# A change to a kernel

A Trainium2 kernel in Tile for eight cores. Each change is traced through the code before it is run; then its result is given, and at the end why.

## The inputs

From the reference program:

~~~python
kernel_name = 'mk_pixart_seq_d1_seqx_r4_4d4d7d'
~~~

The reference program's inputs, by name, type and shape, before any split over the cores:

~~~text
x: bfloat16 [4, 1024, 256]
cond_1024: bfloat16 [4, 256]
ctx_768: bfloat16 [4, 77, 192]
L0_xcond_ln1_w: bfloat16 [256]
L0_xcond_ln1_b: bfloat16 [256]
L0_xcond_g1_w: bfloat16 [256, 256]
L0_xcond_g1_b: bfloat16 [256]
L0_xcond_b1_w: bfloat16 [256, 256]
L0_xcond_b1_b: bfloat16 [256]
L0_xcond_ln2_w: bfloat16 [256]
L0_xcond_ln2_b: bfloat16 [256]
L0_xcond_g2_w: bfloat16 [256, 256]
L0_xcond_g2_b: bfloat16 [256]
L0_xcond_b2_w: bfloat16 [256, 256]
L0_xcond_b2_b: bfloat16 [256]
L0_xcond_sa_wq: bfloat16 [256, 1024]
L0_xcond_sa_wkv: bfloat16 [256, 2048]
L0_xcond_sa_wo: bfloat16 [1024, 256]
L0_xcond_sa_bo: bfloat16 [256]
L0_xcond_ca_lnc_w: bfloat16 [192]
L0_xcond_ca_lnc_b: bfloat16 [192]
L0_xcond_ca_wq: bfloat16 [256, 1024]
L0_xcond_ca_wkv: bfloat16 [192, 2048]
L0_xcond_ca_wo: bfloat16 [1024, 256]
L0_xcond_ca_bo: bfloat16 [256]
L0_xcond_ff_w1: bfloat16 [256, 1024]
L0_xcond_ff_b1: bfloat16 [1024]
L0_xcond_ff_w2: bfloat16 [1024, 256]
L0_xcond_ff_b2: bfloat16 [256]
~~~

## The kernel

This version passes the check below. Parts that the changes do not touch are left out, as marked.

~~~python
import contextlib
import ml_dtypes
import numpy as np
import concourse.bass as bass
import concourse.tile as tile
from concourse import mybir
from concourse.replica_groups import get_cc_xor_peer_info
F32 = mybir.dt.float32
BF = mybir.dt.bfloat16
FH = mybir.dt.float16
AF = mybir.ActivationFunctionType
ALU = mybir.AluOpType
PSUM = bass.MemoryType.PSUM
P_ = "L0_xcond_"
NT = 1024
MC = 77
GROUPS = [list(range(8))]
SHIFT = -64.0
def input_shard_spec():
    pair = ("core_a", "core_b")
    return {
        "x": (pair, None, None),
        "cond_1024": (pair, None),
        "ctx_768": (pair, None, None),
        P_ + "sa_wq": (None, "hbm"),
        P_ + "sa_wo": ("hbm", None),
    }
def _tables():
    inv = 1.0 / 10000.0 ** (np.arange(0, 64, 2, dtype=np.float64) / 64)
    ang = np.arange(NT, dtype=np.float64)[:, None] * inv[None, :]
    return np.sin(ang).T, np.cos(ang).T
def _tok_order(t):
    return np.ascontiguousarray(t.reshape(32, 2, 128, 4).transpose(0, 1, 3, 2).reshape(32, 1024))
class Step:
    def __init__(self, fn, pe, posts, deps, acc, S, group, last, late):
        self.late = late
        self.fn, self.pe, self.posts, self.deps = fn, pe, posts, deps
        self.acc, self.S, self.group, self.last = acc, S, group, last
        self.done = False
        self.pe_end = self.ready = 0.0
class Order:
    HOP = 0.12
    def __init__(self):
        self.t = 0.0
        self.free = {"D": 0.0, "A": 0.0, "G": 0.0}
        self.accs = [[0.0], [0.0]]
        self.Ss = [[0.0], [0.0], [0.0]]
        self.n_acc = 2
        self.idle = None
        self.units, self.fill = [], []
        self.log = []
    def add(self, fn, pe=0.0, posts=(), deps=(), acc=0, S=0, group=None, last=True, unit=False, late=False):
        st = Step(fn, pe, [p if isinstance(p, list) else [(p,)] for p in posts], list(deps), acc, S, group, last, late)
        (self.units if unit else self.fill).append(st)
        return st
    def start(self, st):
        t = self.t
        for d in st.deps:
            d, after_pe = d if isinstance(d, tuple) else (d, False)
            if not d.done:
                return None
            t = max(t, (d.pe_end if after_pe else d.ready) + self.HOP)
        for objs, k in ((self.accs, st.acc), (self.Ss, st.S)):
            n = self.n_acc if objs is self.accs else 3
            for o in objs[len(objs) - n:len(objs) - n + k]:
                if o[0] is None:
                    return None
                t = max(t, o[0] + 0.06)
        if st.posts and not st.S:
            t = max(t, min(self.free[alt[0][0]] for alt in st.posts[0]) - 1.2 - st.pe)
        return t
    def emit(self, st, t):
# ... lines 73 to 89 left out
        at = end + self.HOP
        for i, alts in enumerate(st.posts):
# ... lines 92 to 101 left out
            for j, (e, c) in enumerate(alt):
# ... lines 103 to 110 left out
                at += self.HOP
        st.pe_end, st.ready, st.done = end, at, True
        self.log.append((t, end, at))
        st.fn(*[p for p, a in zip(picks, st.posts) if len(a) > 1])
    def run_units(self):
        while self.units or any(st.group and not st.last for st in self.fill):
            self.step(lambda st: not st.late if self.units else bool(st.group))
    def run_rest(self):
        while self.fill:
            self.step(lambda st: True)
    def step(self, ok):
        if self.units:
            t = self.start(self.units[0])
            if t is not None and t <= self.t + 0.2:
                return self.emit(self.units.pop(0), t)
        best = None
        for st in self.fill:
            t = self.start(st) if ok(st) else None
            if t is None:
                continue
            if best is None or t < best[0] - 0.05:
                best = (t, st)
            if t <= self.t + 0.02:
                break
        if self.units:
            t = self.start(self.units[0])
            if t is not None and (best is None or t <= best[0]):
                return self.emit(self.units.pop(0), t)
        assert best is not None, "no step can start"
        self.fill.remove(best[1])
        self.emit(best[1], best[0])
class Chunk:
    def __init__(self, name, t0, n):
        self.name, self.t0, self.n = name, t0, n
        self.nt = n // 128
        self.per = 512 // n
def kernel(tc, ins, outs):
# ... lines 148 to 151 left out
    own0 = h * 512
    par0 = (1 - h) * 512
    sin_np, cos_np = _tables()
    tab_np = np.concatenate([np.tile(_tok_order(cos_np), (4, 1)), np.tile(_tok_order(sin_np), (4, 1))], 0)
    tab_d = nc.inline_tensor(tab_np.astype(np.float16), name="rope_tab")
    ck = np.concatenate([np.tile(cos_np[:, :MC], (4, 1)), np.tile(sin_np[:, :MC], (4, 1))], 1)
# ... lines 158 to 160 left out
    def G(n):
        return ins[P_ + n]
    with contextlib.ExitStack() as st:
        sb = st.enter_context(tc.tile_pool(name="sb", bufs=1))
        wk = st.enter_context(tc.tile_pool(name="wk", bufs=2))
        banks = contextlib.ExitStack()
        ps = banks.enter_context(tc.tile_pool(name="ps", bufs=3, space=PSUM))
        pa = banks.enter_context(tc.tile_pool(name="pa", bufs=2, space=PSUM))
        xt = sb.tile([128, 8, 256], BF, name="xt")
        x3 = ins["x"][0]
        sm = sb.tile([32, 128], BF, name="sm")
        nc.vector.memset(sm[:], 0.0)
        eps = sb.tile([128, 1], F32, name="eps")
        nc.vector.memset(eps[:], 1e-5)
        sm2 = sb.tile([32, 128], BF, name="sm2")
        nc.vector.memset(sm2[:], 0.0)
        gw = {n: sb.tile([128, 2, 256], BF, name=n) for n in ("g1_w", "b1_w", "g2_w", "b2_w")}
        def ld(eng, t, src):
            eng.dma_start(t, src.rearrange("(k p) m -> p k m", p=src.shape[0] // t.shape[1]))
        def ld_row(eng, t, r, k, src, w=128):
            eng.dma_start(t[r:r + k, 0:w], src.rearrange("(a b) -> a b", b=w))
        nc.sync.dma_start(xt[:, 0:4, :], x3[bass.ds(par0, 512), :].rearrange("(p j) d -> p j d", j=4))
        identh = sb.tile([128, 128], FH, name="identh")
        identb = sb.tile([128, 128], BF, name="identb")
# ... lines 185 to 193 left out
        nc.scalar.preload_act_table_set("natural_log_exp_and_others")
        nc.sync.dma_start(xt[:, 4:8, :], x3[bass.ds(own0, 512), :].rearrange("(p j) d -> p j d", j=4))
        wkv = sb.tile([128, 2, 2, 512], BF, name="wkv")
        nc.sync.dma_start(wkv[:, 0, :, :], G("sa_wkv")[:, bass.ds(own0, 512)].rearrange("(k p) m -> p k m", p=128))
        wq = sb.tile([128, 2, 512], BF, name="wq")
        ld(nc.sync, wq[:], G("sa_wq"))
        tab = sb.tile([128, 2, 1024], FH, name="tab", tag="tab")
        td = tab_d[:, :].rearrange("(t p) n -> p t n", p=128)
        nc.sync.dma_start(tab[:, :, 0:512], td[:, :, bass.ds(par0, 512)])
        nc.sync.dma_start(tab[:, :, 512:1024], td[:, :, bass.ds(own0, 512)])
        nc.sync.dma_start(wkv[:, 1, :, :], G("sa_wkv")[:, bass.ds(own0 + 1024, 512)].rearrange("(k p) m -> p k m", p=128))
        ctx = sb.tile([MC, 192], BF, name="ctx")
        nc.sync.dma_start(ctx[:], ins["ctx_768"][0])
        ckt = sb.tile([128, 2, MC], F32, name="ckt")
        nc.sync.dma_start(ckt[:], ck_d[:, :].rearrange("p (t n) -> p t n", t=2))
        cwkv = sb.tile([128, 4096], BF, name="cwkv", tag="cwkv")[0:96, :].rearrange("p (k m) -> p k m", k=2)
        ld(nc.sync, cwkv, G("ca_wkv"))
        wo = sb.tile([128, 4, 256], BF, name="wo")
        ld(nc.sync, wo[:], G("sa_wo"))
        ld(nc.sync, gw["g2_w"][:], G("g2_w"))
        ld(nc.sync, gw["b2_w"][:], G("b2_w"))
        cwq = sb.tile([128, 2, 1024], BF, name="cwq")
        ld(nc.sync, cwq[:], G("ca_wq"))
        cwo = sb.tile([128, 8, 256], BF, name="cwo")
        ld(nc.sync, cwo[:], G("ca_wo"))
        w1 = sb.tile([128, 2, 1024], BF, name="w1")
        ld(nc.sync, w1[:], G("ff_w1"))
        w2 = sb.tile([128, 8, 256], BF, name="w2")
# ... lines 222 to 226 left out
        bo = sb.tile([128, 3, 256], BF, name="bo")
        for i, n in enumerate(("sa_bo", "ca_bo", "ff_b2")):
            nc.sync.dma_start(bo[:, i, :], G(n).rearrange("(a b) -> a b", a=1).broadcast_to([128, 256]))
        V = sb.tile([128, 4160], BF, name="V", tag="V")[:].rearrange("p (t h d) -> p t h d", t=8, h=8)
        nc.gpsimd.memset(V[:, :, :, 64:65], 1.0)
        V2 = sb.tile([MC, 16, 65], BF, name="V2")
        nc.gpsimd.memset(V2[:, :, 64:65], 1.0)
        pools = {"acc": pa}
        def acc(name="acc"):
            return pools["acc"].tile([128, 512], F32, name=name, tag="acc")
        def acc16(dt, name="acch"):
            return pools["acc"].tile([128, 1024], dt, name=name, tag="acc")
        def wide(name="S"):
            return ps.tile([128, 2, 512], F32, name=name, tag="S")
        def adaln_params(i, smx, smT, gn, bn, wcol, bcol, gcol):
# ... lines 242 to 247 left out
            T = sb.tile([128, 4], F32, name=f"T{i}")
            A = sb.tile([128, 2], F32, name=f"A{i}")
            B = sb.tile([128, 2], F32, name=f"B{i}")
# ... lines 251 to 255 left out
        def small_T(smx, name):
            pt = acc16(BF)
            nc.tensor.transpose(pt[:, 0:32], smx[:, :], identb[0:32, 0:32])
            t = sb.tile([128, 32], F32, name=name)
            nc.vector.tensor_copy(t[:], pt[:, 0:32])
            return t, pt
        def ln_stats(stat_srcs, np_=128, defer=False):
            n = len(stat_srcs)
            stt = wk.tile([128, 4, 6], F32, name="stt")
            mv = wk.tile([128, 4, 2], F32, name="mv", bufs=4)
            rs = wk.tile([128, 4], F32, name="rs", bufs=4)
            for j, t in enumerate(stat_srcs):
                nc.vector.bn_stats(stt[:np_, j, :], t)
                nc.vector.bn_aggr(mv[:np_, j, :], stt[:np_, j, :])
            return (mv, rs) if defer else ln_rs(n, mv, rs, np_)
        def ln_rs(n, mv, rs, np_=128):
            nc.scalar.activation(rs[:np_, :n], mv[:np_, 0:n, 1], AF.Ln, bias=eps[:np_])
            nc.scalar.activation(rs[:np_, :n], rs[:np_, :n], AF.Exp, scale=-0.5)
            return mv, rs
        def ln_z(tiles, mv, rs, np_=128):
            d = tiles[0].shape[-1]
            z = wk.tile([128, 4, 256], FH, name="z")
            for j, t in enumerate(tiles):
                nc.vector.tensor_scalar(z[:np_, j, :d], t, mv[:np_, j, 0:1], rs[:np_, j:j + 1],
                                        ALU.subtract, ALU.mult)
            return z
        def ln_T(z, n, yT, AB, n0, act=(0, 1)):
            A, B = AB
            ps2 = [acc16(FH, "yTp") for _ in range(2)]
            for j in range(n):
                for m in range(2):
                    nc.tensor.transpose(ps2[m][:, j * 128:(j + 1) * 128], z[:, j, m * 128:(m + 1) * 128], identh[:])
            for m in range(2):
                o = yT[:, m, n0:n0 + n * 128]
                i_ = ps2[m][:, 0:n * 128]
                if act[m]:
                    nc.scalar.activation(o, i_, AF.Identity, scale=A[:, m:m + 1], bias=B[:, m:m + 1])
                else:
                    nc.vector.tensor_scalar(o, i_, A[:, m:m + 1], B[:, m:m + 1], ALU.mult, ALU.add)
        def mm2(dst, w, c, yt, n0, n):
            for k in range(2):
                nc.tensor.matmul(dst, w[:, k, c], yt[:, k, n0:n0 + n], start=(k == 0), stop=(k == 1))
        def rope_tiles():
            return (wk.tile([128, 2, 512], FH, name="mc"), wk.tile([128, 2, 512], FH, name="ms"))
        def rope_add(dst, mc, ms, sl, eng):
            eng[0].tensor_tensor(dst[:, 0, :], mc[:, 0, sl], ms[:, 1, sl], ALU.subtract)
            eng[1].tensor_tensor(dst[:, 1, :], ms[:, 0, sl], mc[:, 1, sl], ALU.add)
        yT = sb.tile([128, 2, 1024], FH, name="yT", tag="yT")
        KT = [sb.tile([128, 2, 1024], FH, name=f"KT{g}", tag=f"KT{g}") for g in range(2)]
        QT = {}
        VP = (nc.vector, nc.gpsimd)
        PP = (nc.gpsimd, nc.gpsimd)
        last_rope = []
        def rope_steps(w, col0, n0, n, dst, deps, fast=False):
            box = []
            deps = list(deps) + last_rope[-2:-1]
            tabs = tab[:, :, n0:n0 + n]
            def half(e):
                if e == 0:
                    box.extend(rope_tiles())
                p = acc("pE")
                mm2(p[:, :n], w, slice(col0 + e, col0 + 256, 2), yT, n0, n)
                for m_, ti in zip(box, (0, 1)):
                    nc.vector.tensor_tensor(m_[:, e, :n], p[:, :n], tabs[:, ti, :], ALU.mult)
                if e == 1:
                    rope_add(dst(), *box, slice(0, n), (nc.vector if fast else nc.gpsimd, nc.gpsimd))
            def both():
                box.extend(rope_tiles())
                p = acc("pEO")
                pv_ = p[:].rearrange("p (e n) -> p e n", e=2)
                for e in range(2):
                    mm2(pv_[:, e, :], w, slice(col0 + e, col0 + 256, 2), yT, n0, n)
                for m_, ti in zip(box, (0, 1)):
                    nc.vector.tensor_tensor(m_[:, :, :n], pv_, tabs[:, ti, :].unsqueeze(1).broadcast_to([128, 2, n]), ALU.mult)
                rope_add(dst(), *box, slice(0, n), (nc.gpsimd, nc.gpsimd))
# ... lines 331 to 337 left out
        def k_steps(g, c, deps, fast=False):
            return rope_steps(wkv[:, 0], g * 256, c * 512, 512, lambda: KT[g][:, :, c * 512:(c + 1) * 512], deps, fast)
        def q_steps(g, ck, deps):
            def dst():
                QT[g, ck.name] = sb.tile([128, 2, ck.n], FH, name=f"QT{g}{ck.name}")
                return QT[g, ck.name]
            return rope_steps(wq, g * 256, ck.t0 * 128, ck.n, dst, deps)
        def v_proj(t):
            p = acc("pV")
            for k in range(2):
                nc.tensor.matmul(p[:], yT[:, k, t * 128:(t + 1) * 128], wkv[:, 1, k, :], start=(k == 0), stop=(k == 1))
            nc.vector.tensor_copy(V[:, t, :, 0:64], p[:].rearrange("p (h d) -> p h d", d=64))
        R1 = sb.tile([128, 8, 8], F32, name="R1")
        R2 = sb.tile([128, 4, 16], F32, name="R2")
        class Unit:
            def __init__(self, ck, g, kts, Pt):
                self.ck, self.g, self.kts, self.Pt = ck, g, kts, Pt
            def __call__(self):
                n = self.ck.n
                S = [wide() for _ in range(2)]
# ... lines 358 to 364 left out
                for a in range(2):
                    pt_ = wk.tile([128, 2, 512], BF, name="P", tag=f"P{a}", bufs=PBUFS[a])
# ... lines 367 to 369 left out
        def pv_norm(p, slots_q, slots_h, Obv, rv):
            ns = slots_q * slots_h
            v = p[:, 0:ns * 65].rearrange("p (q h e) -> p q h e", q=slots_q, h=slots_h)
            nc.vector.reciprocal(rv, v[:, :, :, 64])
            nc.vector.tensor_tensor(Obv, v[:, :, :, 0:64], rv.unsqueeze(3).broadcast_to([128, slots_q, slots_h, 64]), ALU.mult)
# ... lines 375 to 389 left out
        def pv_steps(ck, g, Pt, deps):
            out_ = []
            for i0 in range(0, 4, ck.per):
                box, group, prev = [], [], []
                for sl in range(4):
                    L_ = sl == 3
                    st_ = O.add(lambda i0=i0, sl=sl, box=box: pv_atom(ck, g, Pt, i0, sl, box), .3,
                                [("D", .6)] if L_ else [], list(deps) + prev, acc=1 if sl == 0 else 0, group=group, last=L_)
                    prev = [(st_, True)]
                    out_.append(st_)
            return out_
        def copy(o, i_, act):
            if act:
                nc.scalar.copy(o, i_)
            else:
                nc.vector.tensor_copy(o, i_)
        def o_T(Ob, OT, qt, nm, act=False):
            p = acc16(BF, "OTp")
            for m in range(nm):
                nc.tensor.transpose(p[:, m * 128:(m + 1) * 128], Ob[:, qt, m * 128:(m + 1) * 128], identb[:])
            copy(OT[:, :, qt * 128:(qt + 1) * 128], p[:, 0:nm * 128].rearrange("p (m t) -> p m t", m=nm), act)
        def out_proj(OTs, nm, w, qt):
            p = acc("pW")
            for m in range(nm):
                nc.tensor.matmul(p[:, 0:256], OTs[:, m, qt * 128:(qt + 1) * 128], w[:, m, :], start=(m == 0), stop=(m == nm - 1))
            return p
        shift = SHIFT
        C0 = Chunk("p", 0, 512)
        OWN = [Chunk("a", 4, 256), Chunk("b", 6, 256)]
        OB = {c.name: sb.tile([128, c.nt, 512], BF, name=f"Ob{c.name}", tag=f"ob_{c.name}") for c in [C0] + OWN}
        OT = {c.name: sb.tile([128, 4, c.n], BF, name=f"OT{c.name}", tag=f"ot_{c.name}") for c in [C0] + OWN}
        part = sb.tile([128, 4, 256], BF, name="part")
        recv = sb.tile([128, 4, 256], BF, name="recv")
        K2 = sb.tile([128, 4, 3, MC], FH, name="K2")
        xr = sb.tile([128, 4, 256], F32, name="xr", tag="res")
        x1b = sb.tile([128, 4, 256], F32, name="x1_bias")
        cT = sb.tile([96, 2, MC], FH, name="cT")
        cst = []
        def ctx_stats():
            cst.append(ln_stats([ctx[:]], MC, defer=True))
        def ctx_rs():
            cst.append(ln_rs(1, *cst[0], MC))
        def ctx_T():
            zc = ln_z([ctx[:]], *cst[1], MC)
            pc = acc16(FH, "pc")
            for m in range(2):
                nc.tensor.transpose(pc[:96, m * 128:m * 128 + MC], zc[:MC, 0, m * 96:(m + 1) * 96], identh[:MC, :MC])
            for m in range(2):
                nc.vector.tensor_scalar(cT[:, m, :], pc[:96, m * 128:m * 128 + MC], smT2[:96, 16 + m:17 + m],
                                        smT2[:96, 18 + m:19 + m], ALU.mult, ALU.add)
        def ctx_k(g):
            p = acc("pK2")
            pv_ = p[:, 0:2 * MC].rearrange("p (e n) -> p e n", e=2)
            for e in range(2):
                mm2(pv_[:, e, :], cwkv, slice(g * 256 + e, g * 256 + 256, 2), cT, 0, MC)
            mc, ms = rope_tiles()
            for m_, ti in ((mc, 0), (ms, 1)):
                nc.vector.tensor_tensor(m_[:, :, :MC], pv_, ckt[:, ti, :].unsqueeze(1).broadcast_to([128, 2, MC]), ALU.mult)
            rope_add(K2[:, g, 0:2, :], mc, ms, slice(0, MC), (nc.gpsimd, nc.gpsimd))
            nc.gpsimd.tensor_scalar(K2[:, g, 2, :], K2[:, g, 0, :], -1.0, 0.0, ALU.mult, ALU.add)
        def ctx_v(g):
            p = acc("pV2")
            for k in range(2):
                nc.tensor.matmul(p[:MC, :], cT[:, k, :], cwkv[:, k, 1024 + g * 512:1024 + (g + 1) * 512],
                                 start=(k == 0), stop=(k == 1))
            nc.vector.tensor_copy(V2[:, g * 8:(g + 1) * 8, 0:64], p[:MC, :].rearrange("p (h d) -> p h d", d=64))
        POOL = [mybir.EngineType.Pool]
        def peer_send(cc, sem, dst, src, arm, rank_xor):
            pi = get_cc_xor_peer_info(arm.logical, rank_xor)
            cc.remote_dma(dst, src, remote_sem=sem, pid=pi.peer_pid, routing_id=pi.peer_routing_id,
                          dma_engine_mask=pi.peer_dma_mask)
        def arrivals(arm, rank_xor):
            return bin(get_cc_xor_peer_info(arm.logical ^ rank_xor, rank_xor).peer_dma_mask).count("1")
        def send_partial():
            flat = [t[:].rearrange("p a b -> p (a b)") for t in (recv, part)]
            with tc.collective(replica_groups=GROUPS, shared_outs=[flat[0]], sems=1) as cc:
                for arm in tc.SwitchCoreId(POOL, n=128):
                    peer_send(cc, cc.sems[0], *flat, arm, 1)
                    cc.wait_inc(cc.sems[0], arrivals(arm, 1), acquire=[flat[0]])
        EV = {}
        def ev_alloc(t0, tag, size):
            t = sb.tile([128, size], BF, name=f"every{t0}", tag=tag)[:, 0:4096].rearrange("p (t r f) -> p t r f", t=2, r=8)
            nc.gpsimd.memset(t[:, :, 1:8, :], 0.0)
            for i in range(2):
                EV[t0 + i] = t[:, i]
        def out_piece(cc, t):
            ev, sem = EV[t], cc.sems[t]
            for arm in tc.SwitchCoreId(POOL, n=128):
                r = arm.logical % 8
                if r:
                    peer_send(cc, sem, ev[:, r, :], ev[:, 0, :], arm, r)
                else:
                    cc.wait_entry_barrier(synchronizes=[])
                    cc.wait_inc(sem, sum(arrivals(arm, x) for x in range(1, 8)), acquire=[ev[:, 1:8, :]])
            nc.sync.dma_start(out.rearrange("b (r p j) d -> p (b r) j d", r=2, j=4)[:, :, t, :], ev)
        X1, X2, Y2, Y3, HT = {}, {}, {}, {}, {}
        class CA:
            def __init__(self, ck):
                self.ck, self.q4, self.P, self.Ob = ck, {}, {}, None
            def proj(self, g, act):
                n0 = self.ck.t0 * 128
                p = acc("pQ")
                pv = p[:].rearrange("p (e n) -> p e n", e=2)
                for e in range(2):
                    mm2(pv[:, e, :], cwq, slice(g * 256 + e, g * 256 + 256, 2), Y2[self.ck.name], 0, 256)
                q4 = wk.tile([128, 2, 2, 256], FH, name="q4", bufs=4)
                tb = tab[:, :, n0:n0 + 256].unsqueeze(2).broadcast_to([128, 2, 2, 256])
                if act:
                    qs = wk.tile([128, 2, 512], FH, name="qs2", tag="qs")[:, :, 0:256]
                    nc.scalar.copy(qs, pv)
                    nc.gpsimd.tensor_tensor(q4[:], qs.unsqueeze(1).broadcast_to([128, 2, 2, 256]), tb, ALU.mult)
                else:
                    nc.vector.tensor_tensor(q4[:], pv.unsqueeze(1).broadcast_to([128, 2, 2, 256]), tb, ALU.mult)
                self.q4[g] = q4
            def unit(self, u):
                S = [acc("S2") for _ in range(4)]
# ... lines 506 to 513 left out
                for i in range(4):
                    pt_ = wk.tile([128, 512], BF, name="PC", tag="PC", bufs=8)
                    nc.scalar.activation(pt_[:MC], S[i][:MC], AF.Exp, scale=0.125)
                    self.P[u, i] = pt_
            def pv(self, u, i):
                p = acc("pO2")
                for qt in range(2):
                    for gi in range(2):
                        sl = qt * 2 + gi
                        c0 = gi * 256 + qt * 128
                        nc.tensor.matmul(p[:, sl * 65:sl * 65 + 65], self.P[u, i][:MC, c0:c0 + 128],
                                         V2[:, 8 * u + 4 * gi + i, :], start=True, stop=True)
                t0 = self.ck.t0 - 4
                if self.Ob is None:
                    self.Ob = sb.tile([128, self.ck.nt, 1024], BF, name=f"Ob2{self.ck.name}", tag={"a": "KT0", "b": "KT1"}[self.ck.name])
                hh = slice(8 * u + i, 8 * u + i + 5, 4)
                pv_norm(p, 2, 2, self.Ob[:].rearrange("p q (h d) -> p q h d", d=64)[:, :, hh, :], R2[:, t0:t0 + 2, hh])
            def outT(self, qt, act):
                if qt == 0:
                    self.OT = sb.tile([128, 8, self.ck.n], BF, name=f"OT2{self.ck.name}")
                o_T(self.Ob, self.OT, qt, 8, act)
            def outW(self, qt):
                ck = self.ck
                if qt == 0:
                    X2[ck.name] = sb.tile([128, ck.nt, 256], BF, name=f"x2{ck.name}")
                p = out_proj(self.OT, 8, cwo, qt)
                nc.vector.tensor_tensor(X2[ck.name][:, qt, :], p[:, 0:256], x1b[:, ck.t0 - 4 + qt, :], ALU.add)
        def saT(ck, qt, act):
            o_T(OB[ck.name], OT[ck.name], qt, 4, act)
        def saW(ck, qt):
            if qt == 0:
                X1[ck.name] = sb.tile([128, ck.nt, 256], BF, name=f"x1{ck.name}")
            p = out_proj(OT[ck.name], 4, wo, qt)
            nc.vector.tensor_tensor(X1[ck.name][:, qt, :], p[:, 0:256], xr[:, ck.t0 - 4 + qt, :], ALU.add)
        def plus_bias(dst, src, i):
            nc.gpsimd.tensor_tensor(dst, src, bo[:, i, :].unsqueeze(1).broadcast_to(list(src.shape)), ALU.add)
        hT = {}
        def ffn1(ck, m0):
            if m0 == 0:
                hT[ck.name] = sb.tile([128, 8, 256], BF, name=f"hT{ck.name}", tag={"a": "ob_p", "b": "ot_p"}[ck.name])
            p = acc("pH")
            for i in range(2):
                mm2(p[:, i * 256:i * 256 + 256], w1, slice((m0 + i) * 128, (m0 + i + 1) * 128), Y3[ck.name], 0, 256)
            for i in range(2):
                m = m0 + i
                nc.scalar.activation(hT[ck.name][:, m, :], p[:, i * 256:i * 256 + 256], AF.Gelu, bias=smT2[:, 8 + m:9 + m])
        def ffn2(ck, qt):
            t = ck.t0 - 4 + qt
            p = acc("pF")
            for m in range(8):
                nc.tensor.matmul(p[:, 0:256], hT[ck.name][:, m, qt * 128:(qt + 1) * 128], w2[:, m, :], start=(m == 0), stop=(m == 7))
            nc.vector.tensor_tensor(EV[t][:, 0, :], p[:, 0:256], x2b[0][:, t, :], ALU.add)
        x2b = []
        A, B = OWN
        O = Order()
        PBUFS = (11, 14)
        def part_T(qt, act=0):
            o_T(OB["p"], OT["p"], qt, 4, act)
        def part_W(qt, act=0):
            p = out_proj(OT["p"], 4, wo, qt)
            copy(part[:, qt, :], p[:, 0:256], act)
        ALL = {mybir.EngineType.PE, mybir.EngineType.Activation, mybir.EngineType.DVE, mybir.EngineType.Pool}
        with tc.manual_schedule(engines=ALL):
            pd = wide("pd")
            def spin(n, w=256):
                for _ in range(n):
                    nc.tensor.matmul(pd[:, 0, 0:w], xt[:, 0, 0:128], xt[:, 0, 0:w], start=True, stop=True)
            def stats(t, j0, n):
                for j in range(j0, j0 + n):
                    nc.vector.bn_stats(t[0][:, j, :], xt[:, t[3] + j, :])
                    nc.vector.bn_aggr(t[1][:, j, :], t[0][:, j, :])
            def stat_tiles(c):
                return (wk.tile([128, 4, 6], F32, name="stt"), wk.tile([128, 4, 2], F32, name="mv", bufs=4),
                        wk.tile([128, 4], F32, name="rs", bufs=4), c)
# ... lines 588 to 590 left out
            condT = sb.tile([128, 2], BF, name="condT")
# ... lines 592 to 603 left out
            QT[0, "p"] = sb.tile([128, 2, 512], FH, name="QT0p")
# ... lines 605 to 612 left out
            qs = wk.tile([128, 2, 512], FH, name="qs", tag="qs")
            ks = wk.tile([128, 2, 512], FH, name="ks", tag="qs")
            for e in range(2):
                nc.scalar.copy(qs[:, e, :], pQ[e])
            def products(ms_, src, sl, n):
                for m_, ti in zip(ms_, (0, 1)):
                    nc.vector.tensor_tensor(m_[:, :, 0:n], src, tab[:, ti, sl].unsqueeze(1).broadcast_to([128, 2, n]), ALU.mult)
# ... lines 620 to 640 left out
            def norm_chain(key, srcs, n, dstf, AB, n0, deps, table=()):
                bx = {}
                def stat(j):
                    if j == 0:
                        bx["stt"] = wk.tile([128, 4, 6], F32, name="stt")
                        bx["mv"] = wk.tile([128, 4, 2], F32, name="mv", bufs=4)
                        bx["rs"] = wk.tile([128, 4], F32, name="rs", bufs=4)
                    nc.vector.bn_stats(bx["stt"][:, j, :], srcs(j))
                    nc.vector.bn_aggr(bx["mv"][:, j, :], bx["stt"][:, j, :])
                def rs():
                    ln_rs(n, bx["mv"], bx["rs"])
                def zz():
                    bx["z"] = ln_z([srcs(j) for j in range(n)], bx["mv"], bx["rs"])
                def tt(a0, a1):
                    ln_T(bx["z"], n, dstf(), AB(), n0, (a0, a1))
# ... lines 656 to 673 left out
            PT, U, PV = {}, {}, {}
# ... lines 675 to 700 left out
            FLEX_T = [[(("D", .35),), (("A", .5),)]]
            FLEX_W = [[(("D", .35),), (("A", .5),)]]
# ... lines 703 to 706 left out
            smT2 = sb.tile([128, 32], F32, name="smT2")
            AB2 = []
            def small2():
                p2 = acc16(BF)
                nc.tensor.transpose(p2[:, 0:32], sm2[:, :], identb[0:32, 0:32])
                nc.vector.tensor_copy(smT2[:], p2[:, 0:32])
            pT = [O.add(lambda a, qt=qt: part_T(qt, a), .3, FLEX_T, PV["p", 0] + PV["p", 1], acc=1) for qt in range(4)]
            pW = [O.add(lambda a, qt=qt: part_W(qt, a), .55, FLEX_W, [pT[qt]], acc=1) for qt in range(4)]
            snd = O.add(send_partial, 0, [("G", 1.0)], pW)
            got = O.add(lambda: None, 0, [("G", .01)], [snd])
            qdep[0, "b"] = [q_steps(0, B, [y1])]
            qdep[1, "b"] = [q_steps(1, B, [y1])]
# ... lines 719 to 738 left out
            def sa_out(ck):
                T = [O.add(lambda a, qt=qt: saT(ck, qt, a), .3, FLEX_T, PV[ck.name, 0] + PV[ck.name, 1], acc=1) for qt in range(2)]
                W = [O.add(lambda qt=qt: saW(ck, qt), .55, [("D", .4)], [T[qt], xrs[OWN.index(ck)]], acc=1) for qt in range(2)]
                t0 = ck.t0 - 4
                O.add(lambda: plus_bias(x1b[:, t0:t0 + 2, :], X1[ck.name][:], 1), 0, [("G", 1.2)], W)
                return W, O.fill[-1]
            def y2_of(ck, w):
                def dst():
                    Y2[ck.name] = sb.tile([128, 2, ck.n], FH, name=f"y2{ck.name}")
                    return Y2[ck.name]
                return norm_chain("y2", lambda j: X1[ck.name][:, j, :], 2, dst, lambda: AB1, 0, w)
            def ca_steps(ca_, y2, xb_, prev):
                ck = ca_.ck
                pj, un, pvl = [], [], []
                for u in range(2):
                    for g in (2 * u, 2 * u + 1):
                        dd = [y2] + ([(prev["un"][u], True)] if prev else [])
                        pj.append(O.add(lambda a, g=g: ca_.proj(g, a), .55, [[(("D", 1.2),), (("A", .5), ("G", 2.3))]], dd, acc=1))
                    dd = ck_ + pj[-2:] + ([(x, True) for x in prev["pv"][4 * u:4 * u + 4]] if prev else [])
                    un.append(O.add(lambda u=u: ca_.unit(u), 1.2, [("A", .5)] * 4, dd, acc=4, late=True))
                    for i in range(4):
                        pvl.append(O.add(lambda u=u, i=i: ca_.pv(u, i), .14, [("D", .6)],
                                         [un[u]] + cv + [(x, True) for x in allu], acc=1, late=True))
                T = [O.add(lambda a, qt=qt: ca_.outT(qt, a), .5, [[(("D", .6),), (("A", .9),)]], pvl, acc=1) for qt in range(2)]
                W = [O.add(lambda qt=qt: ca_.outW(qt), 1.1, [("D", .4)], [T[qt], xb_], acc=1) for qt in range(2)]
                return {"un": un, "pv": pvl, "W": W}
            def y3_of(ck, w, table=()):
                def dst():
                    Y3[ck.name] = sb.tile([128, 2, 256], FH, name=f"y3{ck.name}")
                    return Y3[ck.name]
                return norm_chain("y3", lambda j: X2[ck.name][:, j, :], 2, dst, lambda: AB2[0], 0, w, table)
            def table(name, deps):
                return O.add(lambda: nc.scalar.preload_act_table_set(name), 0, [("A", 1.3)], deps)
            def x2b_step(ck, w):
                t0 = ck.t0 - 4
                def f():
                    if not x2b:
                        x2b.append(sb.tile([128, 4, 256], F32, name="x2_bias", tag="res"))
                    plus_bias(x2b[0][:, t0:t0 + 2, :], X2[ck.name][:], 2)
                return O.add(f, 0, [("G", 1.2)], w + [(x, True) for x in saws])
            def ffn_steps(ck, y3, tb, xb_, more=()):
                f1 = [O.add(lambda m=m: ffn1(ck, m), .55, [("A", .62)], [y3, tb], acc=1) for m in range(0, 8, 2)]
                f2 = []
                for qt in range(2):
                    f2.append(O.add(lambda qt=qt: ffn2(ck, qt), 1.1, [("D", .4)], f1 + [xb_], acc=1))
                    O.add(lambda t=ck.t0 - 4 + qt: out_piece(cc[0], t), 0, [("G", 1.5)], [f2[-1], opened])
                return f1, f2
# ... lines 786 to 792 left out
            opened = O.add(lambda: cc.append(st.enter_context(tc.collective(
                replica_groups=GROUPS, shared_outs=[EV[t][:, 1:8, :] for t in range(4)], sems=4, stream="gather"))),
                0, [("G", .5)], [ev0, ev1])
            yB, _ = y2_of(B, wB)
            dA = ca_steps(caA, yA, xA, None)
            x2A = x2b_step(A, dA["W"])
            y3A, rsA = y3_of(A, dA["W"])
            dB = ca_steps(caB, yB, xB, dA)
            tb1 = table("gelu_and_others", [(x, True) for x in dB["un"]] + [(rsA, True)])
            fA, gA = ffn_steps(A, y3A, tb1, x2A)
            tb2 = table("natural_log_exp_and_others", [(x, True) for x in fA])
            x2B = x2b_step(B, dB["W"])
            y3B, rsB = y3_of(B, dB["W"], [tb2])
            tb3 = table("gelu_and_others", [(rsB, True)])
# ... lines 807 to 813 left out
            pools["acc"] = st.enter_context(tc.tile_pool(name="pt", bufs=7, space=PSUM, reuse_waits="tile"))
            pd2 = st.enter_context(tc.tile_pool(name="pd", bufs=1, space=PSUM, reuse_waits="tile"))
            pd = pd2.tile([128, 2, 256], F32, name="pd2")
            O.n_acc = 7
            O.accs = [[O.t + 1.0] for _ in range(7)]
            O.idle = spin
            O.run_rest()
~~~

## The check

Each version is built for the chip and then run in the instruction-level simulator with its race detector on. The run must end, and the outputs must be finite and agree with the reference within bounds. A version can fail by a data race, a semaphore race, a deadlock, NaN or inf, wrong values, a read of memory that it has not written, or a refusal by the build. The simulator fills memory that was never written with NaN and refuses most reads of bytes that still belong to an earlier tile. Tile gives a tile its slot at its first write; tiles of one tag take their slots in the order in which the code first writes them, while other ready work may be reordered; a deadlock over slots is found when the kernel is built.

## Change 1, to the kernel above

~~~diff
--- before.py
+++ after.py
@@ -16,14 +16,13 @@
 MC = 77
 GROUPS = [list(range(8))]
 SHIFT = -64.0
+R_MIN, R_MAX = 1e-37, 1e26
 def input_shard_spec():
     pair = ("core_a", "core_b")
     return {
         "x": (pair, None, None),
         "cond_1024": (pair, None),
         "ctx_768": (pair, None, None),
-        P_ + "sa_wq": (None, "hbm"),
-        P_ + "sa_wo": ("hbm", None),
     }
 def _tables():
     inv = 1.0 / 10000.0 ** (np.arange(0, 64, 2, dtype=np.float64) / 64)
@@ -34,6 +33,7 @@
 class Step:
     def __init__(self, fn, pe, posts, deps, acc, S, group, last, late):
         self.late = late
+        self.phase = 0
         self.fn, self.pe, self.posts, self.deps = fn, pe, posts, deps
         self.acc, self.S, self.group, self.last = acc, S, group, last
         self.done = False
@@ -46,11 +46,13 @@
         self.accs = [[0.0], [0.0]]
         self.Ss = [[0.0], [0.0], [0.0]]
         self.n_acc = 2
+        self.phase = 0
         self.idle = None
         self.units, self.fill = [], []
         self.log = []
     def add(self, fn, pe=0.0, posts=(), deps=(), acc=0, S=0, group=None, last=True, unit=False, late=False):
         st = Step(fn, pe, [p if isinstance(p, list) else [(p,)] for p in posts], list(deps), acc, S, group, last, late)
+        st.phase = self.phase
         (self.units if unit else self.fill).append(st)
         return st
     def start(self, st):
@@ -114,10 +116,10 @@
         st.fn(*[p for p, a in zip(picks, st.posts) if len(a) > 1])
     def run_units(self):
         while self.units or any(st.group and not st.last for st in self.fill):
-            self.step(lambda st: not st.late if self.units else bool(st.group))
-    def run_rest(self):
-        while self.fill:
-            self.step(lambda st: True)
+            self.step(lambda st: not st.late and st.phase == 0 if self.units else bool(st.group))
+    def run_rest(self, phase):
+        while any(st.phase <= phase for st in self.fill):
+            self.step(lambda st: st.phase <= phase)
     def step(self, ok):
         if self.units:
             t = self.start(self.units[0])
@@ -196,7 +198,7 @@
         wkv = sb.tile([128, 2, 2, 512], BF, name="wkv")
         nc.sync.dma_start(wkv[:, 0, :, :], G("sa_wkv")[:, bass.ds(own0, 512)].rearrange("(k p) m -> p k m", p=128))
         wq = sb.tile([128, 2, 512], BF, name="wq")
-        ld(nc.sync, wq[:], G("sa_wq"))
+        ld(nc.sync, wq[:], G("sa_wq")[:, bass.ds(own0, 512)])
         tab = sb.tile([128, 2, 1024], FH, name="tab", tag="tab")
         td = tab_d[:, :].rearrange("(t p) n -> p t n", p=128)
         nc.sync.dma_start(tab[:, :, 0:512], td[:, :, bass.ds(par0, 512)])
@@ -209,7 +211,7 @@
         cwkv = sb.tile([128, 4096], BF, name="cwkv", tag="cwkv")[0:96, :].rearrange("p (k m) -> p k m", k=2)
         ld(nc.sync, cwkv, G("ca_wkv"))
         wo = sb.tile([128, 4, 256], BF, name="wo")
-        ld(nc.sync, wo[:], G("sa_wo"))
+        ld(nc.sync, wo[:], G("sa_wo")[bass.ds(own0, 512), :])
         ld(nc.sync, gw["g2_w"][:], G("g2_w"))
         ld(nc.sync, gw["b2_w"][:], G("b2_w"))
         cwq = sb.tile([128, 2, 1024], BF, name="cwq")
@@ -418,8 +420,9 @@
         OWN = [Chunk("a", 4, 256), Chunk("b", 6, 256)]
         OB = {c.name: sb.tile([128, c.nt, 512], BF, name=f"Ob{c.name}", tag=f"ob_{c.name}") for c in [C0] + OWN}
         OT = {c.name: sb.tile([128, 4, c.n], BF, name=f"OT{c.name}", tag=f"ot_{c.name}") for c in [C0] + OWN}
-        part = sb.tile([128, 4, 256], BF, name="part")
-        recv = sb.tile([128, 4, 256], BF, name="recv")
+        part_t = sb.tile([128, 1026], BF, name="part")
+        recv_t = sb.tile([128, 1026], BF, name="recv")
+        part, recv = [t[:, 0:1024].rearrange("p (a b) -> p a b", a=4) for t in (part_t, recv_t)]
         K2 = sb.tile([128, 4, 3, MC], FH, name="K2")
         xr = sb.tile([128, 4, 256], F32, name="xr", tag="res")
         x1b = sb.tile([128, 4, 256], F32, name="x1_bias")
@@ -461,7 +464,7 @@
         def arrivals(arm, rank_xor):
             return bin(get_cc_xor_peer_info(arm.logical ^ rank_xor, rank_xor).peer_dma_mask).count("1")
         def send_partial():
-            flat = [t[:].rearrange("p a b -> p (a b)") for t in (recv, part)]
+            flat = [recv_t[:], part_t[:]]
             with tc.collective(replica_groups=GROUPS, shared_outs=[flat[0]], sems=1) as cc:
                 for arm in tc.SwitchCoreId(POOL, n=128):
                     peer_send(cc, cc.sems[0], *flat, arm, 1)
@@ -485,7 +488,7 @@
         X1, X2, Y2, Y3, HT = {}, {}, {}, {}, {}
         class CA:
             def __init__(self, ck):
-                self.ck, self.q4, self.P, self.Ob = ck, {}, {}, None
+                self.ck, self.q4, self.P, self.Ob, self.OT = ck, {}, {}, None, None
             def proj(self, g, act):
                 n0 = self.ck.t0 * 128
                 p = acc("pQ")
@@ -529,12 +532,12 @@
                 hh = slice(8 * u + i, 8 * u + i + 5, 4)
                 pv_norm(p, 2, 2, self.Ob[:].rearrange("p q (h d) -> p q h d", d=64)[:, :, hh, :], R2[:, t0:t0 + 2, hh])
             def outT(self, qt, act):
-                if qt == 0:
+                if self.OT is None:
                     self.OT = sb.tile([128, 8, self.ck.n], BF, name=f"OT2{self.ck.name}")
                 o_T(self.Ob, self.OT, qt, 8, act)
             def outW(self, qt):
                 ck = self.ck
-                if qt == 0:
+                if ck.name not in X2:
                     X2[ck.name] = sb.tile([128, ck.nt, 256], BF, name=f"x2{ck.name}")
                 p = out_proj(self.OT, 8, cwo, qt)
                 nc.vector.tensor_tensor(X2[ck.name][:, qt, :], p[:, 0:256], x1b[:, ck.t0 - 4 + qt, :], ALU.add)
@@ -564,6 +567,133 @@
                 nc.tensor.matmul(p[:, 0:256], hT[ck.name][:, m, qt * 128:(qt + 1) * 128], w2[:, m, :], start=(m == 0), stop=(m == 7))
             nc.vector.tensor_tensor(EV[t][:, 0, :], p[:, 0:256], x2b[0][:, t, :], ALU.add)
         x2b = []
+        flags = sb.tile([128, 4], BF, name="flags")
+        ones = sb.tile([128, 1], BF, name="ones")
+        nc.gpsimd.memset(ones[:], 1.0)
+        nc.gpsimd.memset(part_t[:, 1024:1026], 0.0)
+        flag_i = sb.tile([1, 1], mybir.dt.int32, name="flag_i")
+        def out_of_range(R, dst):
+            a, b = R.shape[1], R.shape[2]
+            c = wk.tile([128, 4, 8], F32, name="chk", bufs=1)[:].rearrange("p a b -> p (a b)")[:, 0:a * b].rearrange("p (a b) -> p a b", a=a)
+            nc.vector.tensor_scalar(c, R, R_MIN, R_MAX, ALU.max, ALU.min)
+            nc.vector.tensor_tensor(c, c, R, ALU.not_equal)
+            n = wk.tile([128, 1], F32, name="chkn", bufs=1)
+            nc.vector.reduce_sum(n[:], c, axis=mybir.AxisListType.XY)
+            nc.vector.tensor_copy(dst, n[:])
+        def sum_flags():
+            p = acc("pflag")
+            nc.tensor.matmul(p[0:1, 0:4], ones[:], flags[:], start=True, stop=True)
+            n = wk.tile([1, 1], F32, name="chks", bufs=1)
+            nc.vector.reduce_sum(n[:], p[0:1, 0:4], axis=mybir.AxisListType.X)
+            nc.vector.tensor_scalar(flag_i[:], n[:], 1.0, 0.0, ALU.min, ALU.add)
+        def softmax_rows(srcs, n, P):
+            mx = wk.tile([128, 4], F32, name="mx")
+            ls = wk.tile([128, 4], F32, name="ls")
+            k = len(srcs)
+            for j, p in enumerate(srcs):
+                nc.vector.reduce_max(mx[:, j:j + 1], p, axis=mybir.AxisListType.X)
+            nc.vector.reduce_max(mx[:, 2:3], mx[:, 0:k], axis=mybir.AxisListType.X)
+            nc.vector.tensor_scalar(mx[:, 3:4], mx[:, 2:3], -0.125, 0.0, ALU.mult, ALU.add)
+            for j, p in enumerate(srcs):
+                nc.scalar.activation(P[:, j * n:(j + 1) * n], p, AF.Exp, scale=0.125, bias=mx[:, 3:4], accum_out=ls[:, j:j + 1])
+            nc.vector.reduce_sum(ls[:, 2:3], ls[:, 0:k], axis=mybir.AxisListType.X)
+            nc.vector.reciprocal(ls[:, 3:4], ls[:, 2:3])
+            return ls[:, 3:4]
+        def attend_with_max(caA, caB):
+            def big(name):
+                return wk.tile([128, 2, 512], BF, name=name, tag="P1", bufs=PBUFS[1])
+            def small(dt=BF):
+                t = wk.tile([128, 2, 512], dt, name="slow", tag="P0", bufs=PBUFS[0])
+                return t[:].rearrange("p a b -> p (a b)")
+            def bigh(name):
+                return wk.tile([128, 2, 512], FH, name=name, tag="P1", bufs=PBUFS[1])
+            def rope(dst, w, yt, n0, n, t0):
+                m = rope_tiles()
+                for e in range(2):
+                    p = acc("ps_e")
+                    mm2(p[:, :n], w, slice(e, 256, 2), yt, n0, n)
+                    for m_, ti in zip(m, (0, 1)):
+                        nc.vector.tensor_tensor(m_[:, e, :n], p[:, :n], tab[:, ti, t0:t0 + n], ALU.mult)
+                rope_add(dst, *m, slice(0, n), (nc.vector, nc.vector))
+            O4 = [big(f"sO{t}")[:].rearrange("p a b -> p (a b)") for t in range(4)]
+            wo4 = [big(f"swo{i}")[:].rearrange("p a (k m) -> p (a k) m", m=256) for i in range(2)]
+            for i in range(2):
+                ld(nc.sync, wo4[i], G("sa_wo")[i * 512:(i + 1) * 512, :])
+            KE, Qs = [bigh(f"sK{e}") for e in range(2)], bigh("sQ")
+            Vs = [big(f"sV{i}")[:].rearrange("p a (k m) -> p (a k) m", m=256) for i in range(2)]
+            ws = [big(f"sw{i}")[:, :, 0:256] for i in range(3)]
+            for g in range(4):
+                c = slice(g * 256, g * 256 + 256)
+                ld(nc.sync, ws[0], G("sa_wq")[:, c])
+                ld(nc.sync, ws[1], G("sa_wkv")[:, c])
+                ld(nc.sync, ws[2], G("sa_wkv")[:, 1024 + g * 256:1024 + g * 256 + 256])
+                rope(Qs[:], ws[0], yT, 512, 512, 512)
+                for hf in range(2):
+                    rope(KE[hf][:], ws[1], yT, hf * 512, 512, hf * 512)
+                for kt in range(8):
+                    p = acc("sV")
+                    for k in range(2):
+                        nc.tensor.matmul(p[:, 0:256], yT[:, k, kt * 128:(kt + 1) * 128], ws[2][:, k, :], start=(k == 0), stop=(k == 1))
+                    nc.vector.tensor_copy(Vs[kt // 4][:, kt % 4, :], p[:, 0:256])
+                for t in range(4):
+                    for i in range(4):
+                        r = slice(32 * i, 32 * i + 32)
+                        S = [acc("sS") for _ in range(2)]
+                        for hf in range(2):
+                            for e in range(2):
+                                nc.tensor.matmul(S[hf][:], Qs[r, e, t * 128:(t + 1) * 128], KE[hf][r, e, :],
+                                                 start=(e == 0), stop=(e == 1))
+                        P = small()
+                        rcp = softmax_rows([x[:] for x in S], 512, P)
+                        pt = acc16(BF)
+                        for kt in range(8):
+                            nc.tensor.transpose(pt[:, kt * 128:(kt + 1) * 128], P[:, kt * 128:(kt + 1) * 128], identb[:])
+                        PTs = small()
+                        nc.vector.tensor_copy(PTs, pt[:])
+                        p = acc("sO")
+                        for kt in range(8):
+                            nc.tensor.matmul(p[:, 0:64], PTs[:, kt * 128:(kt + 1) * 128], Vs[kt // 4][:, kt % 4, i * 64:i * 64 + 64],
+                                             start=(kt == 0), stop=(kt == 7))
+                        hh = 4 * g + i
+                        nc.vector.tensor_scalar(O4[t][:, hh * 64:hh * 64 + 64], p[:, 0:64], rcp, 0.0, ALU.mult, ALU.add)
+            for t in range(4):
+                pt = acc16(BF)
+                for m in range(8):
+                    nc.tensor.transpose(pt[:, m * 128:(m + 1) * 128], O4[t][:, m * 128:(m + 1) * 128], identb[:])
+                OTs = small()
+                nc.vector.tensor_copy(OTs, pt[:])
+                p = acc("sW")
+                for m in range(8):
+                    nc.tensor.matmul(p[:, 0:256], OTs[:, m * 128:(m + 1) * 128], wo4[m // 4][:, m % 4, :], start=(m == 0), stop=(m == 7))
+                ck = OWN[t // 2]
+                nc.gpsimd.tensor_tensor(x1b[:, t, :], xt[:, 4 + t, :], bo[:, 0, :], ALU.add)
+                nc.vector.tensor_tensor(X1[ck.name][:, t % 2, :], p[:, 0:256], x1b[:, t, :], ALU.add)
+                nc.gpsimd.tensor_tensor(x1b[:, t, :], X1[ck.name][:, t % 2, :], bo[:, 1, :], ALU.add)
+            for ca_ in (caA, caB):
+                ck = ca_.ck
+                tiles = [X1[ck.name][:, j, :] for j in range(2)]
+                z = ln_z(tiles, *ln_stats(tiles))
+                ln_T(z, 2, Y2[ck.name], AB1, 0, (0, 0))
+                n0 = ck.t0 * 128
+                for g in range(4):
+                    q = small(FH)[:, 0:512].rearrange("p (e n) -> p e n", e=2)
+                    rope(q, cwq[:, :, g * 256:g * 256 + 256], Y2[ck.name], 0, 256, n0)
+                    for qt in range(2):
+                        for i in range(4):
+                            r = slice(32 * i, 32 * i + 32)
+                            S = acc("sS")
+                            for e in range(2):
+                                nc.tensor.matmul(S[:, 0:MC], q[r, e, qt * 128:(qt + 1) * 128], K2[r, g, e, :], start=(e == 0), stop=(e == 1))
+                            P = small()
+                            rcp = softmax_rows([S[:, 0:MC]], MC, P)
+                            pt = acc16(BF)
+                            nc.tensor.transpose(pt[:MC, 0:128], P[:, 0:MC], identb[:])
+                            PTs = small()
+                            nc.vector.tensor_copy(PTs[:MC, 0:128], pt[:MC, 0:128])
+                            p = acc("sO")
+                            hh = 4 * g + i
+                            nc.tensor.matmul(p[:, 0:64], PTs[:MC, 0:128], V2[:, hh, 0:64], start=True, stop=True)
+                            nc.vector.tensor_scalar(ca_.Ob[:, qt, hh * 64:hh * 64 + 64], p[:, 0:64], rcp, 0.0, ALU.mult, ALU.add)
         A, B = OWN
         O = Order()
         PBUFS = (11, 14)
@@ -712,7 +842,8 @@
                 nc.vector.tensor_copy(smT2[:], p2[:, 0:32])
             pT = [O.add(lambda a, qt=qt: part_T(qt, a), .3, FLEX_T, PV["p", 0] + PV["p", 1], acc=1) for qt in range(4)]
             pW = [O.add(lambda a, qt=qt: part_W(qt, a), .55, FLEX_W, [pT[qt]], acc=1) for qt in range(4)]
-            snd = O.add(send_partial, 0, [("G", 1.0)], pW)
+            fp = O.add(lambda: out_of_range(R1[:, 0:4, :], part_t[:, 1024:1025]), 0, [("D", .7)], PV["p", 0] + PV["p", 1])
+            snd = O.add(send_partial, 0, [("G", 1.0)], pW + [fp])
             got = O.add(lambda: None, 0, [("G", .01)], [snd])
             qdep[0, "b"] = [q_steps(0, B, [y1])]
             qdep[1, "b"] = [q_steps(1, B, [y1])]
@@ -759,9 +890,10 @@
                     for i in range(4):
                         pvl.append(O.add(lambda u=u, i=i: ca_.pv(u, i), .14, [("D", .6)],
                                          [un[u]] + cv + [(x, True) for x in allu], acc=1, late=True))
-                T = [O.add(lambda a, qt=qt: ca_.outT(qt, a), .5, [[(("D", .6),), (("A", .9),)]], pvl, acc=1) for qt in range(2)]
-                W = [O.add(lambda qt=qt: ca_.outW(qt), 1.1, [("D", .4)], [T[qt], xb_], acc=1) for qt in range(2)]
-                return {"un": un, "pv": pvl, "W": W}
+                return {"un": un, "pv": pvl}
+            def out_steps(ca_, xb_, d):
+                T = [O.add(lambda a, qt=qt: ca_.outT(qt, a), .5, [[(("D", .6),), (("A", .9),)]], d["pv"], acc=1) for qt in range(2)]
+                return [O.add(lambda qt=qt: ca_.outW(qt), 1.1, [("D", .4)], [T[qt], xb_], acc=1) for qt in range(2)]
             def y3_of(ck, w, table=()):
                 def dst():
                     Y3[ck.name] = sb.tile([128, 2, 256], FH, name=f"y3{ck.name}")
@@ -795,9 +927,17 @@
                 0, [("G", .5)], [ev0, ev1])
             yB, _ = y2_of(B, wB)
             dA = ca_steps(caA, yA, xA, None)
+            dA["W"] = out_steps(caA, xA, dA)
             x2A = x2b_step(A, dA["W"])
+            dB = ca_steps(caB, yB, xB, dA)
+            chk = [O.add(lambda: nc.vector.tensor_copy(flags[:, 0:1], recv_t[:, 1024:1025]), 0, [("D", .1)], [got])]
+            for k_, (R, pv_) in enumerate(((R1[:, 4:8, :], PV["a", 0] + PV["a", 1] + PV["b", 0] + PV["b", 1]),
+                                           (R2[:, 0:2, :], dA["pv"]), (R2[:, 2:4, :], dB["pv"]))):
+                chk.append(O.add(lambda R=R, k_=k_: out_of_range(R, flags[:, k_ + 1:k_ + 2]), 0, [("D", .7)], pv_))
+            O.add(sum_flags, .1, [("D", .3)], chk, acc=1)
+            O.phase = 1
+            dB["W"] = out_steps(caB, xB, dB)
             y3A, rsA = y3_of(A, dA["W"])
-            dB = ca_steps(caB, yB, xB, dA)
             tb1 = table("gelu_and_others", [(x, True) for x in dB["un"]] + [(rsA, True)])
             fA, gA = ffn_steps(A, y3A, tb1, x2A)
             tb2 = table("natural_log_exp_and_others", [(x, True) for x in fA])
@@ -817,4 +957,13 @@
             O.n_acc = 7
             O.accs = [[O.t + 1.0] for _ in range(7)]
             O.idle = spin
-            O.run_rest()
+            O.run_rest(0)
+            bad = nc.values_load(flag_i[0:1, 0:1], min_val=0, max_val=1,
+                                 skip_runtime_bounds_check_because="the loaded value is a count clamped to at most 1")
+            with tc.If(bad > 0):
+                attend_with_max(caA, caB)
+                for qt in range(2):
+                    caA.outT(qt, 0)
+                    caA.outW(qt)
+                plus_bias(x2b[0][:, 0:2, :], X2["a"][:], 2)
+            O.run_rest(1)
~~~

### Trace

1. The diff, hunk by hunk.
- Constants `R_MIN, R_MAX`. The `sa_wq` and `sa_wo` shard entries go, and their loads now slice with `bass.ds(own0, 512)`.
- `Step.phase` and `Order.phase` are added. `run_units` admits fill steps of phase 0, and `run_rest(phase)` is bounded.
- `part` and `recv` become views of `part_t` and `recv_t`, [128,1026] BF. `send_partial` sends all 1026 columns.
- `CA.outT` and `outW` create their tiles by a None or dictionary test.
- New tiles include `flags`, `ones`, `flag_i`, `chk`, `chkn`, `chks`, `mx` and `ls`. New functions are `out_of_range`, `sum_flags`, `softmax_rows` and `attend_with_max`.
- Steps `fp`, `chk` and `sum_flags` are added, `out_steps` is split from `ca_steps`, and a `tc.If` stands between two `run_rest` calls.

2. Weight loads. `wq` gets `G("sa_wq")[:, ds(own0,512)]`, shape [256,512], and `ld` computes p = 256//2 = 128. `wo` gets [512,256], p = 512//4 = 128. `wkv` and `x3` already use the same register on `nc.sync`. These are the head columns that `wkv` takes with `own0`, so Q, K and V stay in agreement.

3. Is every byte of the 1026 columns written before the send? `part` covers columns 0..1023, four `part_W` steps of 256. Columns 1024:1026 get `nc.gpsimd.memset(part_t[:, 1024:1026], 0.0)`, and `fp` rewrites 1024. `snd` has deps `pW + [fp]`. On the receiver, `acquire=[flat[0]]` now names all of `recv_t[:]`, and `flags[:, 0:1]` is copied in a step dependent on `got`. The row is 2052 bytes, a multiple of 4. Closed by the deps of `snd`.

4. `out_of_range`, first and last call. `R1[:, 0:4, :]` gives a=4, b=8, 32 elements. `R2[:, 2:4, :]` gives a=2, b=16, 32 elements. The `chk` tile has 4×8 = 32, so both fit. Operands are fp32 in SBUF on VectorE. `reduce_sum` goes into an F32 tile, and only a count of at most 32 is copied to bf16, which is exact. R2 is fully written: `hh` = 8u+i and 8u+i+4 for u 0..1 and i 0..3 covers 16 heads, with `t0` 0 or 2. R1 is written in `pv_atom` (partly left out); the dependencies name all its steps.

5. `sum_flags`. `ones[:]` is [128,1] and `flags[:]` is [128,4], so the output is p[0:1,0:4], 16 bytes in one bank. Column 0 comes from `recv_t`, columns 1..3 from `k_ + 1`; all four steps are in `chk`, its deps. `flag_i` is int32 written by VectorE from min(n,1). `values_load` reads `flag_i[0:1, 0:1]`, the same bytes.

6. Could the flag be 1 on the drawn inputs? With `SHIFT` -64, a score of 0 gives about e^64/1024 = 6e24, under 1e26, if the shift enters the exponent as its size suggests (the use is in the partly left-out `__call__`). Cross attention uses `scale=0.125` with no shift, so R is near 1/77. Only a row whose mean exponential is below about 0.06 would pass 1e26. A wrong trigger would only run the slow path, so that path needs tracing too.

7. Can phases strand a step? `x2A`, `dA["W"]`, `dB`, `chk`, `sum_flags` and `opened` are added before `O.phase = 1`, and their printed deps are phase 0. `y3A`, `tb1`, the FFN and `dB["W"]` are phase 1. No phase 0 step printed depends on a phase 1 step, so `assert best is not None` holds for `run_rest(0)`. Moving `dB` ahead of `y3A` alters only search order. `run_units` still allows every group to finish.

8. Slots in the slow path, tag `P1`, bufs 14: O4 4, wo4 2, KE 2, Qs 1, Vs 2, ws 3, total 14. Each is made once, so no fifteenth is needed. Previous `P1` tiles are all consumed in phase 0, as every self-attention PV step is phase 0.

9. Tag `P0`, bufs 11. In the cross part `q` lives through 8 trips, each taking `P` and `PTs`, 16 tiles. Does the eleventh tile after `q`, P of trip 5, need q's slot? In a strict rotation it would, and q is read until trip 7. Slots come from a free pool, however, and the tiles of trips 0 to 3 are released by then, so trip 5 takes one of those. At most q plus a few pairs live together.

10. PSUM in the slow path. The accumulators come from `pt`, 7 banks, at most four live per trip (two S, pt, p). `S[hf]` receives e=0 with start and e=1 without, in one bank, from one row tile 32i. Could another row tile write the same bank concurrently? The Trainium skill warns of this for PSUM. The next head takes a new tile, and a bank returns only after its VectorE and ScalarE readers, which waited on the earlier matmuls. Row starts 0, 32, 64, 96 are the tile positions that the skill's TensorE page names. The eight transposes fill one bank, 1024 × 2 B, without accumulation.

11. Shapes there. `wo4[i]` is [128,4,256], source 512 rows, p=128. `ws` views are [128,2,256], source 256 rows. `rope` on `Qs` uses yT columns 512:1024 and tab 512:1024, the own tokens. `V2[:, hh, 0:64]` with hh = 4g+i matches `8u+4gi+i`. `PTs[:MC, 0:128]` is written before use. GpSimd instructions touch `x1b`, `xt`, `bo`, `X1`, `X2` and `x2b`, all SBUF.

12. Stale storage? `attend_with_max` reads, among others, `yT`, `tab`, `K2`, `V2`, `xt` and `cwq`, and writes the `KT`-tagged `Ob`. `yT` and `tab` have explicit tags, and the tags passed to `ev_alloc` are left out. Its view of 4096 BF elements needs 8192 bytes, the size of `cwkv` or, with 4160, `V`; `yT` and `tab` hold 4096 bytes. Neither `V` nor `cwkv` is read in the branch. `xr` is gone to `x2_bias`, and the branch rebuilds the sum from `xt` and `bo`, not `xr`.

13. After the branch. `X1`, `Y2`, `caA.Ob`, `caA.OT`, `X2["a"]` and `x2b` exist from phase 0, so the `is None` and `not in` tests reuse the tiles instead of opening new ones. Phase 1 then reads them on either path. The Exp and Ln calls in the branch precede `tb1`, which is phase 1, so the active table is right. The `If` lies inside the manual schedule and an open collective; its waits are Tile's, and nothing printed forbids it.

14. Space: growth is a few hundred bytes per partition, and the total cannot be formed.

15. Weighing: no printed line yields a fault. The riskiest new access is the branch's reuse of `P0`, `P1` and `yT`, closed by the exact count of 14 and the free-pool allocation. Residual doubt is the `If` within the manual schedule, and space. The forecast is a pass.

Verdict before the run: it passes the check (chance of passing: 74 in 100).

### Result

The version passed the check.

## Why change 1 passed

A near version read memory that it had not written, or went out of bounds:

~~~text
concourse.bass_interp.WorkerFailure: Worker process crashed during simulation: 1 (exit code 1), 2 (exit code 1), 3 (exit code 1), 4 (exit code 1), 5 (exit code 1), 6 (exit code 1), 7 (exit code 1), 8 (exit code 1)
Worker 1 raised RuntimeError: Attempt to read data for sbuf tensor x2a_6875 (id: 812) accessed memory that's potentially conflicting with
- x2a_2539 (line 541, id: 218)
~~~

From that version to this one:

~~~diff
--- before.py
+++ after.py
@@ -489,5 +489,5 @@
         class CA:
             def __init__(self, ck):
-                self.ck, self.q4, self.P, self.Ob = ck, {}, {}, None
+                self.ck, self.q4, self.P, self.Ob, self.OT = ck, {}, {}, None, None
             def proj(self, g, act):
                 n0 = self.ck.t0 * 128
@@ -533,10 +533,10 @@
                 pv_norm(p, 2, 2, self.Ob[:].rearrange("p q (h d) -> p q h d", d=64)[:, :, hh, :], R2[:, t0:t0 + 2, hh])
             def outT(self, qt, act):
-                if qt == 0:
+                if self.OT is None:
                     self.OT = sb.tile([128, 8, self.ck.n], BF, name=f"OT2{self.ck.name}")
                 o_T(self.Ob, self.OT, qt, 8, act)
             def outW(self, qt):
                 ck = self.ck
-                if qt == 0:
+                if ck.name not in X2:
                     X2[ck.name] = sb.tile([128, ck.nt, 256], BF, name=f"x2{ck.name}")
                 p = out_proj(self.OT, 8, cwo, qt)
~~~

The easiest place to break was the branch's second call of `caA.outT(qt, 0)` and `caA.outW(qt)` for qt 0 and 1. Phase 0 has already run both through `out_steps(caA, xA, dA)`, and that run filled `X2["a"]`. Steps recorded outside the branch, the `y3A` chain among them, read `X2["a"]` again in phase 1.

`if ck.name not in X2:` and `if self.OT is None:` keep the branch writing into the tiles that already exist. Whether or not the branch runs, phase 1 reads one `x2a`.

The near version tested `if qt == 0:` in both places. Python traces the body of `tc.If` once, whatever `bad` is, so the call with qt 0 rebound `X2["a"]` to a new tile inside the branch. Later code then read that new tile, which only the branch writes. The message shows exactly two tiles of one name: a read of `x2a_6875` whose bytes potentially conflict with `x2a_2539`. The likely course is that the flag was 0, the branch was skipped, and the bytes still counted as the first tile's.

The rule comes from the message and the check's description: most reads of bytes that still belong to an earlier tile are refused. `OT2a` was made a second time in the same way, but the printed code reads the second one only inside the branch, and the message names only `x2a`.

On a chip. No chip run of this version is shown, and a pass in the simulator leaves that open.

The trace in hindsight. The forecast was right. Step 13 decided it: it names the `is None` and `not in` tests and the phase 1 reads on either path. The last step then calls "the branch's reuse of `P0`, `P1` and `yT`" the riskiest new access; the near version's run shows a fault at `X2["a"]` instead, rebound inside the branch. Step 13's "Phase 1 then reads them on either path" is too broad: of the tiles it lists, the printed phase 1 steps read only `X2["a"]` and `x2b`.

Step 12 says "`yT` and `tab` hold 4096 bytes": each is [128, 2, 1024] in FH, 2 × 1024 × 2 = 4096 bytes per partition, so the figure stands.

The count of 14 `P1` tiles recounts as 4 + 2 + 2 + 1 + 2 + 3.

Steps 9 and 10 rested on the pool's release behaviour, step 6 on the left-out use of `SHIFT`, step 12 on left-out tags. The pass settles the build doubts on `If` and space; the branch's values are likely not run.

To carry over. When a runtime branch calls again a helper that makes a tile and rebinds a Python name, check that code traced after the branch still reads a tile written on both paths.
